# Attention stage: state gather moved to the odd chunk of each batch, PSUM ring uses renumbered, Vector and Pool steps reordered

A Trainium2 kernel in raw Bass, reviewed for correctness before it was run.

## The reference

~~~python
import numpy as np
import jax
import jax.numpy as jnp
def _softmax(x, axis=-1):
    return jax.nn.softmax(x, axis=axis)
def _gelu(x):
    return jax.nn.gelu(x, approximate=True)
def _silu(x):
    return jax.nn.silu(x)
def _sigmoid(x):
    return jax.nn.sigmoid(x)
def _layernorm(x, axis=-1, eps=1e-05):
    m = jnp.mean(x, axis=axis, keepdims=True)
    v = jnp.var(x, axis=axis, keepdims=True)
    return (x - m) / jnp.sqrt(v + eps)
def _scatter_add(tgt, idx, src, axis=0):
    return tgt.at[idx].add(src)
def _segment_sum(src, seg, n):
    return jax.ops.segment_sum(src, seg, n)
kernel_name = 'mk_flamingo_gated_d1_seqx_r4_81cfc3'
def setup_inputs(seed: int=0):
    np.random.seed(seed)
    _w = jnp.asarray
    def _rec_inputs():
        import jax
        import jax.numpy as jnp
        _rk = jax.random.key(seed)
        x = -0.0002928 + 1 * jax.random.normal(jax.random.fold_in(_rk, 1), (16, 256, 512), jnp.float32)
        _lenS = 256 - jax.random.randint(jax.random.fold_in(_rk, 7), (16,), 0, max(1, 256 // 4) + 1, jnp.int32)
        _lenS2 = 256 - jax.random.randint(jax.random.fold_in(_rk, 8), (16,), 0, max(1, 256 // 4) + 1, jnp.int32)
        _ctx_2048P = jax.random.normal(jax.random.fold_in(_rk, 11), (16, 16, 512), jnp.float32)
        _ctx_2048c = jax.random.dirichlet(jax.random.fold_in(_rk, 511), 0.3 * jnp.ones((16,), jnp.float32), (16, 256))
        _ctx_2048t = jnp.einsum('bsk,bkd->bsd', _ctx_2048c, _ctx_2048P)
        _ctx_2048t = _ctx_2048t * jax.lax.rsqrt(jnp.mean(jnp.square(_ctx_2048t)) + 1e-12) * 0.953939
        ctx_2048 = -1.39393e-06 + 0.999914 * (_ctx_2048t + 0.3 * jax.random.normal(jax.random.fold_in(_rk, 611), (16, 256, 512), jnp.float32))
        _g = jax.random.normal(jax.random.fold_in(_rk, 9001), (2, 1), jnp.float32)
        _g = jnp.sign(_g) * jnp.maximum(jnp.abs(_g), 1.0) + (_g == 0) * 1.0
        g_xattn = _g[0]
        g_ffn = _g[1]
        return (x, ctx_2048, g_xattn, g_ffn)
    x, ctx_2048, g_xattn, g_ffn = _rec_inputs()
    def _L0_xattn_setup():
        import jax, jax.numpy as jnp
        import numpy as np
        B, S, E, NH = (2, 256, 512, 16)
        DH = E // NH
        EPS = 1e-06
        def _mlstm_forward(q, k, v, Wi, bi, Wf, bf, ln_scale):
            b, s, e = q.shape
            nh = Wi.shape[1]
            dh = e // nh
            x = jnp.concatenate([q, k, v], axis=-1)
            ig = (x @ Wi + bi).transpose(0, 2, 1)[..., None]
            fg = (x @ Wf + bf).transpose(0, 2, 1)[..., None]
            split = lambda t: t.reshape(b, s, nh, dh).transpose(0, 2, 1, 3)
            qh, kh, vh = (split(q), split(k), split(v))
            log_f = jax.nn.log_sigmoid(fg)
            log_f_cum = jnp.concatenate([jnp.zeros((b, nh, 1, 1), q.dtype), jnp.cumsum(log_f, axis=2)], axis=2)
            fg_mat = log_f_cum - jnp.transpose(log_f_cum, (0, 1, 3, 2))
            ltr = jnp.tril(jnp.ones((s, s), dtype=bool))
            log_fg = jnp.where(ltr, fg_mat[:, :, 1:, 1:], -jnp.inf)
            log_D = log_fg + jnp.transpose(ig, (0, 1, 3, 2))
            max_log_D = jnp.max(log_D, axis=-1, keepdims=True)
            D = jnp.exp(log_D - max_log_D)
            qk = jnp.einsum('bhsd,bhtd->bhst', qh, kh) / jnp.sqrt(jnp.asarray(dh, q.dtype))
            C = qk * D
            normalizer = jnp.maximum(jnp.abs(C.sum(-1, keepdims=True)), jnp.exp(-max_log_D))
            Cn = C / (normalizer + EPS)
            h = jnp.einsum('bhst,bhtd->bhsd', Cn, vh)
            mu = h.mean(-1, keepdims=True)
            var = ((h - mu) ** 2).mean(-1, keepdims=True)
            hn = (h - mu) * jax.lax.rsqrt(var + EPS)
            hn = hn * ln_scale.reshape(1, nh, 1, dh)
            return hn.transpose(0, 2, 1, 3).reshape(b, s, e)
        key = jax.random.key(seed)
        ks = jax.random.split(key, 6)
        q = jax.random.normal(ks[0], (B, S, E), dtype=jnp.float32)
        k = jax.random.normal(ks[1], (B, S, E), dtype=jnp.float32)
        v = jax.random.normal(ks[2], (B, S, E), dtype=jnp.float32)
        Wi = jax.random.normal(ks[3], (3 * E, NH), dtype=jnp.float32) * 0.02
        bi = jax.random.normal(ks[4], (NH,), dtype=jnp.float32) * 0.1
        Wf = jax.random.normal(ks[5], (3 * E, NH), dtype=jnp.float32) * 0.02
        bf = jnp.linspace(3.0, 6.0, NH, dtype=jnp.float32)
        ln_scale = jnp.ones((E,), dtype=jnp.float32)
        return {'q': q, 'k': k, 'v': v, 'Wi': Wi, 'bi': bi, 'Wf': Wf, 'bf': bf, 'ln_scale': ln_scale}
    _L0_xattn_all = _L0_xattn_setup()
    _L0_xattn_in = {k: v for k, v in _L0_xattn_all.items() if k in ('Wi', 'bi', 'Wf', 'bf', 'ln_scale')}
    del _L0_xattn_all
    def _L0_ffn_setup():
        import jax, jax.numpy as jnp
        import numpy as np
        E = 16
        K = 2
        D = 512
        I = 352
        CAP = 256
        VOCAB = 32320
        key = jax.random.key(seed)
        ks = jax.random.split(key, 11)
        B, S = (4, 256)
        sd = 1.0 / np.sqrt(D)
        si = 1.0 / np.sqrt(I)
        return {'x': jax.random.normal(ks[0], (B, S, D), jnp.float32), 'input_ids': jax.random.randint(ks[1], (B, S), 0, VOCAB, dtype=jnp.int64), 'gate_w': jax.random.normal(ks[2], (E, D), jnp.float32) * sd, 'gate_b': jax.random.normal(ks[3], (E,), jnp.float32) * 0.01, 'W1': jax.random.normal(ks[4], (E, I, D), jnp.float32) * sd, 'W3': jax.random.normal(ks[5], (E, I, D), jnp.float32) * sd, 'W2': jax.random.normal(ks[6], (E, D, I), jnp.float32) * si, 'Ws1': jax.random.normal(ks[7], (I, D), jnp.float32) * sd, 'Ws3': jax.random.normal(ks[8], (I, D), jnp.float32) * sd, 'Ws2': jax.random.normal(ks[9], (D, I), jnp.float32) * si}
    _L0_ffn_all = _L0_ffn_setup()
    _L0_ffn_in = {k: v for k, v in _L0_ffn_all.items() if k in ('input_ids', 'gate_w', 'gate_b', 'W1', 'W3', 'W2', 'Ws1', 'Ws3', 'Ws2')}
    del _L0_ffn_all
    return {'x': x, 'ctx_2048': ctx_2048, 'g_xattn': g_xattn, 'g_ffn': g_ffn, 'L0_xattn_Wi': _L0_xattn_in['Wi'], 'L0_xattn_bi': _L0_xattn_in['bi'], 'L0_xattn_Wf': _L0_xattn_in['Wf'], 'L0_xattn_bf': _L0_xattn_in['bf'], 'L0_xattn_ln_scale': _L0_xattn_in['ln_scale'], 'L0_ffn_input_ids': _L0_ffn_in['input_ids'], 'L0_ffn_gate_w': _L0_ffn_in['gate_w'], 'L0_ffn_gate_b': _L0_ffn_in['gate_b'], 'L0_ffn_W1': _L0_ffn_in['W1'], 'L0_ffn_W3': _L0_ffn_in['W3'], 'L0_ffn_W2': _L0_ffn_in['W2'], 'L0_ffn_Ws1': _L0_ffn_in['Ws1'], 'L0_ffn_Ws3': _L0_ffn_in['Ws3'], 'L0_ffn_Ws2': _L0_ffn_in['Ws2']}
def reference(x, ctx_2048, g_xattn, g_ffn, L0_xattn_Wi, L0_xattn_bi, L0_xattn_Wf, L0_xattn_bf, L0_xattn_ln_scale, L0_ffn_input_ids, L0_ffn_gate_w, L0_ffn_gate_b, L0_ffn_W1, L0_ffn_W3, L0_ffn_W2, L0_ffn_Ws1, L0_ffn_Ws3, L0_ffn_Ws2):
    import jax
    import jax.numpy as jnp
    def _L0_xattn_ref(q, k, v, Wi, bi, Wf, bf, ln_scale):
        import jax, jax.numpy as jnp
        import numpy as np
        B, S, E, NH = (2, 256, 512, 16)
        DH = E // NH
        EPS = 1e-06
        def _mlstm_forward(q, k, v, Wi, bi, Wf, bf, ln_scale):
            b, s, e = q.shape
            nh = Wi.shape[1]
            dh = e // nh
            x = jnp.concatenate([q, k, v], axis=-1)
            ig = (x @ Wi + bi).transpose(0, 2, 1)[..., None]
            fg = (x @ Wf + bf).transpose(0, 2, 1)[..., None]
            split = lambda t: t.reshape(b, s, nh, dh).transpose(0, 2, 1, 3)
            qh, kh, vh = (split(q), split(k), split(v))
            log_f = jax.nn.log_sigmoid(fg)
            log_f_cum = jnp.concatenate([jnp.zeros((b, nh, 1, 1), q.dtype), jnp.cumsum(log_f, axis=2)], axis=2)
            fg_mat = log_f_cum - jnp.transpose(log_f_cum, (0, 1, 3, 2))
            ltr = jnp.tril(jnp.ones((s, s), dtype=bool))
            log_fg = jnp.where(ltr, fg_mat[:, :, 1:, 1:], -jnp.inf)
            log_D = log_fg + jnp.transpose(ig, (0, 1, 3, 2))
            max_log_D = jnp.max(log_D, axis=-1, keepdims=True)
            D = jnp.exp(log_D - max_log_D)
            qk = jnp.einsum('bhsd,bhtd->bhst', qh, kh) / jnp.sqrt(jnp.asarray(dh, q.dtype))
            C = qk * D
            normalizer = jnp.maximum(jnp.abs(C.sum(-1, keepdims=True)), jnp.exp(-max_log_D))
            Cn = C / (normalizer + EPS)
            h = jnp.einsum('bhst,bhtd->bhsd', Cn, vh)
            mu = h.mean(-1, keepdims=True)
            var = ((h - mu) ** 2).mean(-1, keepdims=True)
            hn = (h - mu) * jax.lax.rsqrt(var + EPS)
            hn = hn * ln_scale.reshape(1, nh, 1, dh)
            return hn.transpose(0, 2, 1, 3).reshape(b, s, e)
        return _mlstm_forward(q, k, v, Wi, bi, Wf, bf, ln_scale)
    def _L0_ffn_ref(x, input_ids, gate_w, gate_b, W1, W3, W2, Ws1, Ws3, Ws2):
        import jax, jax.numpy as jnp
        import numpy as np
        E = 16
        K = 2
        D = 512
        I = 352
        CAP = 256
        VOCAB = 32320
        shape = x.shape
        xt = x.reshape(-1, D)
        T = xt.shape[0]
        logits = xt.astype(jnp.float32) @ gate_w.astype(jnp.float32).T
        scores = jnp.sqrt(jax.nn.softplus(logits))
        _, idx = jax.lax.top_k(scores + gate_b, K)
        w = jnp.take_along_axis(scores, idx, axis=1)
        w = w / jnp.sum(w, axis=1, keepdims=True)
        e = idx.reshape(-1)
        onehot = jax.nn.one_hot(e, E, dtype=jnp.int32)
        pos = jnp.sum(onehot * (jnp.cumsum(onehot, axis=0) - 1), axis=1)
        valid = pos < CAP
        posc = jnp.where(valid, pos, 0)
        x_pairs = jnp.repeat(xt, K, axis=0)
        x_pairs = jnp.where(valid[:, None], x_pairs, 0.0)
        buf = jnp.zeros((E, CAP, D), xt.dtype).at[e, posc].add(x_pairs)
        g = jnp.einsum('ecd,eid->eci', buf, W1).astype(jnp.float32)
        u = jnp.einsum('ecd,eid->eci', buf, W3).astype(jnp.float32)
        h = (jax.nn.silu(g) * u).astype(xt.dtype)
        out = jnp.einsum('eci,edi->ecd', h, W2)
        y_pairs = out[e, posc] * (w.reshape(-1) * valid)[:, None]
        y = y_pairs.reshape(T, K, D).sum(axis=1)
        gs = jax.nn.silu((xt @ Ws1.T).astype(jnp.float32))
        us = (xt @ Ws3.T).astype(jnp.float32)
        shared = (gs * us).astype(xt.dtype) @ Ws2.T
        return (y + shared).astype(x.dtype).reshape(shape)
    x = x + jnp.tanh(g_xattn[0]) * _L0_xattn_ref(_layernorm(x, axis=-1), ctx_2048, ctx_2048, L0_xattn_Wi, L0_xattn_bi, L0_xattn_Wf, L0_xattn_bf, L0_xattn_ln_scale)
    x = x + jnp.tanh(g_ffn[0]) * _L0_ffn_ref(_layernorm(x, axis=-1), L0_ffn_input_ids, L0_ffn_gate_w, L0_ffn_gate_b, L0_ffn_W1, L0_ffn_W3, L0_ffn_W2, L0_ffn_Ws1, L0_ffn_Ws3, L0_ffn_Ws2)
    return x
_drawn_inputs = setup_inputs
def setup_inputs(seed=0):
    import zlib
    import numpy as np
    out = dict(_drawn_inputs(seed))
    spreads = {'L0_xattn_ln_scale': (1.0, 0.2)}
    factors = {'L0_xattn_bi': 64.0}
    for name, (base, spread) in spreads.items():
        noise = np.random.default_rng([zlib.crc32(name.encode()), seed]).standard_normal(out[name].shape)
        drawn = base * np.exp(spread * noise) if base else spread * noise
        out[name] = jnp.asarray(drawn.astype(out[name].dtype))
    for name, factor in factors.items():
        out[name] = (out[name] * factor).astype(out[name].dtype)
    return out
~~~

## The kernel before

This version passed the check below.

Parts that the change does not touch are left out, as marked.

~~~python
from contextlib import ExitStack
import numpy as np
import concourse.bass as bass
from concourse import mybir
F32 = mybir.dt.float32
F32R = mybir.dt.float32r
BF16 = mybir.dt.bfloat16
U32 = mybir.dt.uint32
ACT = mybir.ActivationFunctionType
ALU = mybir.AluOpType
AX = mybir.AxisListType
P = 128
B, S, D = 16, 256, 512
NH, DH = 16, 32
NT = B * S // P
DC = D // P
E, FI, CAP = 16, 352, 256
FC = -(-FI // P)
FLAST = FI - (FC - 1) * P
HB = B // 2
LN_EPS, CELL_EPS = 1e-5, 1e-6
SCALE = float(DH) ** -0.5
MASKED = -1e30
SMALL_E = 0.01
NOWHERE = 1.0e6
# ... lines 26 to 38 left out
class Pools:
    def __init__(self, nc, ctx):
        self.nc, self.ctx = nc, ctx
    def sb(self, name, shape, dt=F32):
        return self.ctx.enter_context(self.nc.sbuf_tensor(name, shape, dt))
    def ps(self, name, shape, dt=F32):
        return self.ctx.enter_context(self.nc.psum_tensor(name, shape, dt))
    def sem(self, name):
        return self.ctx.enter_context(self.nc.semaphore(name))
# ... lines 48 to 96 left out
def norm_project_stage(nc, g, d, first):
    tag = "g" if first else "r"
    PAIRS = B // 2
    with ExitStack() as ctx:
# ... lines 101 to 113 left out
        if first:
# ... lines 115 to 118 left out
            stored = [a.sem(f"{tag}_stored{k}") for k in range(2)]
            emptied = a.sem("g_emptied")
            later_in = a.sem("g_later_in")
        else:
            emptied = xt_ready
            zeros = a.sb("zeros", [P, D])
            zeroed, tables = a.sem("r_zeroed"), a.sem("r_tables")
# ... lines 126 to 140 left out
        def _(sp):
            if not first:
# ... lines 143 to 147 left out
                sp.wait_ge(tables, 16 * (NT // 8))
                return
            def load_x(p, s):
                load_rows(sp, g, d, p, s)
# ... lines 152 to 226 left out
        def _(pe):
            def turn(i, r):
                p, s = 2 * i + r, r % 2
                pe.wait_ge(xn_ready, p + 1)
                for k in range(2):
                    if r >= 1:
                        pe.wait_ge(emptied, 2 * p + k - 1)
                    for c in range(DC):
                        for j in range(2):
# ... lines 236 to 238 left out
            def project(i, r):
                p, s = 2 * i + r, r % 2
                for k in range(2):
                    n = 2 * p + k
                    pe.wait_ge(xt_ready, n + 1)
                    if first and k == 0:
                        pe.wait_ge(c_in[s], 16 * i + 16 * (r // 2 + 1))
                    if r >= 1:
# ... lines 247 to 276 left out
        def _(act):
# ... lines 278 to 280 left out
            def copy(i, r):
                p = 2 * i + r
                for k in range(2):
# ... lines 284 to 288 left out
                    if first:
                        nc.scalar.activation(g.qT_all[:, bass.ds(n * DC, DC), :], psT[k][:, :, :],
                                             ACT.Copy).then_inc(emptied, 1)
            def sums(i, r):
                p = 2 * i + r
# ... lines 294 to 314 left out
            def step(i, r, is_last):
                if first and r >= 1 and not is_last:
                    load_c(2 * i + r + 1, (r + 1) % 2)
                copy(i, r)
# ... lines 319 to 329 left out
def gate_stage(nc, g, d):
    with ExitStack() as ctx:
# ... lines 332 to 335 left out
        F = a.sb("gF", [P, 2, S])
        am = a.sb("gam", [P, 2, 2, S])
        M = a.sb("gM", [P, 2, S])
# ... lines 339 to 425 left out
                for w in range(2):
                    sp.dma_start(d.am[w].rearrange("q b h t -> (b h) q t")[k * P:(k + 1) * P], parts[:, k, w, :, :]).then_inc(saved, 16)
            sp.wait_ge(saved, 96)
def attention_stage(nc, g, d):
    with ExitStack() as ctx:
        a = Pools(nc, ctx)
        kT = [a.sb(f"kT{u}", [P, DC, S]) for u in range(2)]
        qst = [a.sb(f"qst{u}", [P, DC, S]) for u in range(2)]
        ctxs = [a.sb(f"ctxs{u}", [P, 2, D]) for u in range(2)]
        emb = a.sb("emb", [P, DC, P])
        qsc = a.sb("qsc", [P, DC, P])
        kkw = a.sb("kkw", [P, NH, DH])
        vals = a.sb("vals", [P, 2, NH, DH])
        aml, amr = g.aml, g.amr
        dec = [a.sb(f"dec{c}", [P, 4, 4, P]) for c in range(2)]
        state = a.sb("state", [P, DC, 4, DH])
        back_w = a.sb("back_w", [P, 4, DH + 1])
        outT = a.sb("outT", [P, DC, P])
        numc = [a.sb(f"numc{c}", [P, NH, DH]) for c in range(2)]
        sq = a.sb("sq", [P, NH, DH])
        sm = a.sb("sm", [P, 2, 5, NH])
        psQ = a.ps("psQ", [P, 4, 512])
        ring = [a.ps(f"ring{k}", [P, 512]) for k in range(2)]
        psO = a.ps("psO", [P, 2, 512])
        (filled, emptied, v_ready, qk_done, c_done, inter_done, back_done, sq_ready, o_taken, red_done, ve_ready,
         t_ready, kk_ready, qsc_ready, state_zero, weights_set, chain, pch) = map(
            a.sem, ["at_" + n for n in (
                "filled", "emptied", "v_ready", "qk_done", "c_done", "inter_done", "back_done", "sq_ready", "o_taken",
                "red_done", "ve_ready", "t_ready", "kk_ready", "qsc_ready", "state_zero", "weights_set", "chain",
                "pool")])
        ctx_in = [a.sem(f"at_ctx_in{u}") for u in range(2)]
        em_in = a.sem("at_em_in")
        kT_in = [a.sem(f"at_kT_in{u}") for u in range(2)]
        q_in = [a.sem(f"at_q_in{u}") for u in range(2)]
        am_in = [a.sem(f"at_am_in{c}") for c in range(2)]
        block = ctx.enter_context(nc.Block())
        R0, RPL, LOOPS = 3, 4, 7
        assert R0 + RPL * LOOPS + 1 == NT
        USES = 22
        FIRST = (2, 7, 12, 18, 23, 29, 34)
        LAST2, OUT, STATE = 0, 2, 3
        def next2(r):
            return 4 - r % 2 if r > 0 else 3
        def bank(r, j):
            return ring[(FIRST[r] + j) % 2]
        def uses(i, r, j):
            return USES * i + FIRST[r] + j
        def state_use(i, r):
            return uses(i, r, STATE if r > 0 else STATE - 1)
        def run(eng, chain_obj, per, step, drain):
            for r in range(R0):
                step(0, r, False)
            with eng.Fori(0, LOOPS) as i:
                if chain_obj:
                    chain_obj.enter(i, per)
                for r in range(R0, R0 + RPL):
                    step(i, r, False)
                if chain_obj:
                    chain_obj.leave(LOOPS)
            step(LOOPS, R0, True)
            drain(LOOPS, R0)
        def batch(i, r):
            return 2 * i + r // 2
        @block.sync
        def _(sp):
            def load_keys(b, u):
                sp.dma_start(kT[u][:, :, :], d.ctxT[bass.ds(b, 1)].rearrange("b (c p) t -> p (b c) t", p=P)).then_inc(kT_in[u], 16)
                sp.dma_start(qst[u][:, :, :], g.qT_all[:, bass.ds(b * DC, DC), :]).then_inc(q_in[u], 16)
            def load_ctx(b, u):
                sp.dma_start(ctxs[u][:, :, :], d.ctx[bass.ds(b, 1)].rearrange("b (c p) d -> p (b c) d", p=P)).then_inc(ctx_in[u], 16)
            def load_em(b):
                for k in range(4):
                    src = d.em[bass.ds(b, 1)].rearrange("b (g k) t -> k b g t", k=4)[k]
                    sp.dma_start(emb[32 * k:32 * k + 32, :, :], src.broadcast_to([32, DC, P])).then_inc(em_in, 16)
            def load_decay(b, c):
                lo = 32 * c
                sp.dma_start(aml[lo + 3:lo + 6, :, :], d.am[0][:, bass.ds(b, 1), :, c * P:(c + 1) * P].rearrange(
                    "q b h t -> q (b h) t")).then_inc(am_in[c], 16)
                sp.dma_start(amr[lo:lo + 3, :, :], d.am[1][:, bass.ds(b, 1), :, c * P:(c + 1) * P].rearrange(
                    "q b h t -> q (b h) t")).then_inc(am_in[c], 16)
            def decays_done(n):
                i, r = (0, n) if n < R0 else divmod(n - R0, RPL)
                return uses(i, r if n < R0 else r + R0, LAST2 + 1) + 1
            load_decay(0, 0)
            load_keys(0, 0)
            load_ctx(0, 0)
            load_decay(0, 1)
            load_em(0)
            load_ctx(1, 1)
            for b in range(1, B):
# ... lines 516 to 518 left out
                load_keys(b, b % 2)
                sp.wait_ge(filled, decays_done(2 * b - 2))
                load_decay(b, 0)
                sp.wait_ge(qsc_ready, b)
                load_em(b)
                if b + 1 < B:
                    sp.wait_ge(v_ready, 2 * b)
                    sp.wait_ge(kk_ready, b)
                    load_ctx(b + 1, (b + 1) % 2)
                sp.wait_ge(filled, decays_done(2 * b - 1))
                load_decay(b, 1)
        @block.tensor
        def _(pe):
            def ring_free(use):
                pe.wait_ge(emptied, use - 1)
            def decay(i, r, k, out):
                c = r % 2
# ... lines 536 to 541 left out
                nc.tensor.matmul(out[:, :], g.identb[:, :], g.causal[:, :, :].rearrange("p a t -> p (a t)"), start=False,
                                 stop=True, skip_group_check=True).then_inc(filled, 1)
            def queries(i, r):
                n, u, c = 4 * i + r, (r // 2) % 2, r % 2
# ... lines 546 to 554 left out
                last.then_inc(qk_done, 1)
            def values(i, r, out):
                b, c = batch(i, r), r % 2
                if c == 1:
                    pe.wait_ge(qsc_ready, b + 1)
                    for gg in range(4):
                        last = nc.tensor.matmul(out[:, gg * P:(gg + 1) * P], state[:, gg, :, :].rearrange("p h d -> p (h d)"),
                                                qsc[:, gg, :], start=(gg == 0), stop=False, skip_group_check=True)
                    last.then_inc(inter_done, 1)
                pe.wait_ge(v_ready, 2 * b + c + 1)
                for gg in range(4):
                    for k in range(4):
                        last = nc.tensor.matmul(out[32 * k:32 * k + 32, gg * P:(gg + 1) * P], vals[:, c, 4 * gg + k, :],
                                                dec[c][:, k, gg, :], start=(c == 0 and gg == 0), stop=True,
                                                skip_group_check=True)
                last.then_inc(filled, 1)
            def gather_state(i, r, out):
                b = batch(i, r)
                pe.wait_ge(kk_ready, b + 1)
                pe.wait_ge(v_ready, 2 * b + 1)
                for gg in range(4):
                    for k in range(4):
                        h = 4 * gg + k
                        last = nc.tensor.matmul(out[32 * k:32 * k + 32, gg * DH:(gg + 1) * DH], kkw[:, h, :],
                                                vals[:, 0, h, :], start=True, stop=True)
                last.then_inc(filled, 1)
            def back(i, r, out_use):
                n = 4 * i + r
                pe.wait_ge(emptied, out_use + 1)
                if r >= 1:
                    pe.wait_ge(o_taken, n)
                for gg in range(4):
                    at = (gg % 2) * 132
                    last = nc.tensor.matmul(psO[:, gg // 2, at:at + 132], outT[:, gg, :],
                                            back_w[:, :, :].rearrange("p k e -> p (k e)"), start=True, stop=True)
                last.then_inc(back_done, 1)
            def step(i, r, is_last):
                use = lambda j: uses(i, r, j)
                queries(i, r)
                for k in range(2):
                    ring_free(use(LAST2 + k))
                    decay(i, r, 2 + k, bank(r, LAST2 + k))
                if r >= 1:
                    ring_free(use(OUT))
                    values(i, r - 1, bank(r, OUT))
                if r % 2 == 0:
                    j = STATE if r > 0 else STATE - 1
                    ring_free(use(j))
                    gather_state(i, r, bank(r, j))
                if not is_last:
                    ring_free(use(next2(r)))
                    decay(i, r + 1, 0, bank(r, next2(r)))
                if r >= 1:
                    back(i, r - 1, use(OUT))
                if not is_last:
                    ring_free(use(next2(r) + 1))
                    decay(i, r + 1, 1, bank(r, next2(r) + 1))
            def drain(i, r):
                pe.wait_ge(c_done, 4 * NT)
                ring_free(uses(i, r, OUT + 1))
                values(i, r, bank(r, OUT + 1))
                back(i, r, uses(i, r, OUT + 1))
            for k in range(2):
                decay(0, 0, k, ring[k])
            pe.wait_ge(weights_set, 1)
            run(pe, None, 0, step, drain)
        @block.scalar
        def _(act):
            def exps(r, k, use, src):
                act.wait_ge(filled, use + 1)
                nc.scalar.activation(dec[r % 2][:, k, :, :].rearrange("p a t -> p (a t)"), src[:, :],
                                     ACT.Exp).then_inc(emptied, 1)
            def keep_output(use, src):
                act.wait_ge(filled, use + 1)
                nc.scalar.activation(outT[:, :, :].rearrange("p c t -> p (c t)"), src[:, :], ACT.Copy).then_inc(emptied, 1)
            def keep_state(use, src):
                act.wait_ge(filled, use + 1)
                for k in range(4):
                    last = nc.scalar.activation(state[32 * k:32 * k + 32, :, k, :],
                                                src[32 * k:32 * k + 32, 0:DC * DH].rearrange("p (g e) -> p g e", e=DH),
                                                ACT.Copy, scale=SCALE)
                last.then_inc(emptied, 1)
            def square(i, r):
                n = 4 * i + r
                act.wait_ge(back_done, n + 1)
                if r >= 1:
                    act.wait_ge(red_done, n)
                o = psO[:, :, 0:264].rearrange("p a (h e) -> p a h e", e=DH + 1)[:, :, :, 0:DH]
                nc.scalar.activation(sq[:, :, :].rearrange("p (a h) d -> p a h d", a=2), o, ACT.Square).then_inc(sq_ready, 1)
            def step(i, r, is_last):
                use = lambda j: uses(i, r, j)
                for k in range(2):
                    exps(r, 2 + k, use(LAST2 + k), bank(r, LAST2 + k))
                if r >= 1:
                    keep_output(use(OUT), bank(r, OUT))
                if r % 2 == 0:
                    j = STATE if r > 0 else STATE - 1
                    keep_state(use(j), bank(r, j))
                if not is_last:
                    for k in range(2):
                        exps(r + 1, k, use(next2(r) + k), bank(r, next2(r) + k))
                if r >= 1:
                    square(i, r - 1)
            def drain(i, r):
                keep_output(uses(i, r, OUT + 1), bank(r, OUT + 1))
                square(i, r)
            for k in range(2):
                exps(0, k, k, ring[k])
            act.wait_ge(state_zero, 1)
            run(act, None, 0, step, drain)
        @block.vector
        def _(dve):
            c_ = Chain(dve, chain)
            def tm(kind, i, r):
                return g.tmE[:, kind, bass.ds(batch(i, r) * NH, NH)].rearrange("p (a h) -> p a h", a=2)
            def weigh(i, r, k, use):
                n, c = 4 * i + r, r % 2
                dve.wait_ge(emptied, use + 1)
                if k == 0:
                    dve.wait_ge(qk_done, n + 1)
                dk = dec[c][:, k, :, :].rearrange("p a t -> p (a t)")
                nc.vector.scalar_tensor_tensor(out=dk, in0=psQ[:, k, :], scalar=SCALE, in1=dk,
                                               op0=ALU.mult, op1=ALU.mult).then_inc(c_done, 1)
            def take(i, r):
                n, c = 4 * i + r, r % 2
                v = sm[:, r % 2]
                dve.wait_ge(sq_ready, n + 1)
                o = psO[:, :, 0:264].rearrange("p a (h e) -> p a h e", e=DH + 1)
                total = o[:, :, :, DH]
                half = lambda k: v[:, k, :].rearrange("p (a h) -> p a h", a=2)
                nc.vector.tensor_tensor(numc[c][:, :, :].rearrange("p (a h) d -> p a h d", a=2), o[:, :, :, 0:DH],
                                        g.coef[:, :].rearrange("p (a h d) -> p a h d", a=2, d=DH), ALU.mult)
                c_.link(nc.vector.scalar_tensor_tensor(out=half(0), in0=total, scalar=-1.0, in1=tm(1 + c, i, r),
                                                       op0=ALU.mult, op1=ALU.max))
                c_.link(nc.vector.tensor_tensor(half(1), total, half(0), ALU.max))
                nc.vector.sem_inc(o_taken, 1)
                c_.link(nc.vector.tensor_scalar(v[:, 1, :], v[:, 1, :], CELL_EPS, None, ALU.add))
                nc.vector.scalar_tensor_tensor(out=v[:, 2, :], in0=v[:, 1, :], scalar=CELL_EPS, in1=v[:, 1, :],
                                               op0=ALU.mult, op1=ALU.mult)
                c_.link(nc.vector.tensor_reduce(v[:, 3, :], sq[:, :, :], AX.X, ALU.add))
                nc.vector.sem_inc(red_done, 1)
                nc.vector.scalar_tensor_tensor(out=v[:, 4, :], in0=v[:, 3, :], scalar=1.0 / DH, in1=v[:, 2, :],
                                               op0=ALU.mult, op1=ALU.add).then_inc(ve_ready, 1)
            def residual(i, r):
                n = 4 * i + r
                dve.wait_ge(t_ready, n + 1)
                x = g.xres[:, bass.ds(n, 1), :].rearrange("p a d -> p (a d)")
                nc.vector.tensor_tensor(x, x, numc[r % 2][:, :, :].rearrange("p h d -> p (h d)"), ALU.add)
            nc.vector.memset(state[:, :, :, :], 0.0).then_inc(state_zero, 1)
            def decay_use(i, r, k):
                if k >= 2:
                    return uses(i, r, LAST2 + k - 2)
                return uses(i, r - 1, next2(r - 1) + k) if r > 0 else k
            def step(i, r, is_last):
                for k in range(4):
                    weigh(i, r, k, decay_use(i, r, k))
                if r >= 2:
                    residual(i, r - 2)
                if r >= 1:
                    take(i, r - 1)
            def drain(i, r):
                residual(i, r - 1)
                take(i, r)
                residual(i, r)
            run(dve, c_, 4 * 4, step, drain)
        @block.gpsimd
        def _(pool):
            c_ = Chain(pool, pch)
            c_.link(nc.gpsimd.memset(back_w[:, :, :], -1.0 / DH))
            for pattern, base, sign, compare, fill in (
                    ([[-DH, 4], [-1, DH + 1]], 0, 1, ALU.not_equal, 1.0 - 1.0 / DH),
                    ([[-DH, 4], [0, DH + 1]], 0, 1, ALU.is_ge, 0.0),
                    ([[DH, 4], [0, DH + 1]], DH - 2, -1, ALU.is_ge, 0.0)):
                c_.link(nc.gpsimd.affine_select(out=back_w[:, :, :], in_=back_w[:, :, :], compare_op=compare, fill=fill,
                                                base=base, pattern=pattern, channel_multiplier=sign))
            c_.link(nc.gpsimd.memset(back_w[:, :, DH:DH + 1], 0.0))
            nc.gpsimd.affine_select(out=back_w[:, :, DH:DH + 1], in_=back_w[:, :, DH:DH + 1], compare_op=ALU.not_equal,
                                    fill=1.0, base=1 - DH, pattern=[[-DH, 4], [0, 1]],
                                    channel_multiplier=1).then_inc(weights_set, 1)
            c_.link(nc.gpsimd.memset(vals[:, :, :, DH - 1:DH], 1.0))
            def keys(i, r):
                b, u = batch(i, r), (r // 2) % 2
                pool.wait_ge(ctx_in[u], 16 * i + 16 * (r // 4 + 1))
                if r >= 2:
                    pool.wait_ge(emptied, state_use(i, r - 2) + 1)
                kw = g.tmE[:, 0, bass.ds(b * NH, NH)].rearrange("p (h o) -> p h o", o=1).broadcast_to([P, NH, DH])
                nc.gpsimd.tensor_tensor(kkw[:, :, :], ctxs[u][:, 0, :].rearrange("p (h d) -> p h d", d=DH), kw,
                                        ALU.mult).then_inc(kk_ready, 1)
            def lift_values(i, r, c):
                b, u = batch(i, r), (r // 2) % 2
                v = ctxs[u][:, c, :].rearrange("p (h d) -> p h d", d=DH)
                nc.gpsimd.tensor_tensor(vals[:, c, :, 0:DH - 1], v[:, :, 0:DH - 1],
                                        v[:, :, DH - 1:DH].broadcast_to([P, NH, DH - 1]), ALU.subtract).then_inc(v_ready, 1)
            def scale_queries(i, r):
                b, u = batch(i, r), (r // 2) % 2
                pool.wait_ge(q_in[u], 16 * i + 16 * (r // 4 + 1))
                pool.wait_ge(em_in, 128 * i + 64 * (r // 2 + 1))
                if r >= 2:
                    pool.wait_ge(inter_done, b)
                nc.gpsimd.tensor_tensor(qsc[:, :, :], qst[u][:, :, P:S], emb[:, :, :], ALU.mult).then_inc(qsc_ready, 1)
            def normalise(i, r):
                n = 4 * i + r
                v = sm[:, r % 2]
                pool.wait_ge(ve_ready, n + 1)
                c_.link(nc.gpsimd.tensor_tensor(v[:, 4, :], v[:, 4, :], g.neghalf[:, 0:NH], ALU.pow))
                nc.gpsimd.tensor_tensor(numc[r % 2][:, :, :], numc[r % 2][:, :, :],
                                        v[:, 4, :].rearrange("p (h o) -> p h o", o=1).broadcast_to([P, NH, DH]),
                                        ALU.mult).then_inc(t_ready, 1)
            keys(0, 0)
            lift_values(0, 0, 0)
            def step(i, r, is_last):
                if r >= 1:
                    normalise(i, r - 1)
                if r % 2 == 0:
                    lift_values(i, r, 1)
                    scale_queries(i, r)
                elif not is_last:
                    keys(i, r + 1)
                    lift_values(i, r + 1, 0)
            run(pool, c_, 4, step, normalise)
def routing_stage(nc, g, d):
    with ExitStack() as ctx:
        a = Pools(nc, ctx)
        ab, e, lu, mask, sp, score, sel, tmp, pos = [a.sb("rt_" + n, [P, NT, E]) for n in
                                                     ("ab", "e", "lu", "mask", "sp", "score", "sel", "tmp", "pos")]
        oh = a.sb("rt_oh", [P, 2, NT, E])
        chosen = a.sb("rt_chosen", [P, NT, E], BF16)
        tot, keep, upto = [a.sb("rt_" + n, [P, E, NT]) for n in ("tot", "keep", "upto")]
        top = a.sb("rt_top", [P, NT, 8])
        topi = a.sb("rt_topi", [P, NT, 8], U32)
        idx, gk, pk, ok, slot = [a.sb("rt_" + n, [P, 2, NT]) for n in ("idx", "gk", "pk", "ok", "slot")]
        den = a.sb("rt_den", [P, NT])
        ps_before = a.ps("rt_before", [P, NT, E])
        ps_total = a.ps("rt_total", [P, NT, E])
        chain, abs_ready, e_ready, sp_ready, score_ready, chosen_ready, counted = map(
            a.sem, ["rt_" + n for n in ("chain", "abs", "e_ready", "sp_ready", "score_ready", "chosen_ready", "counted")])
        w_high, gk_ready, pool_chain = a.sem("rt_w_high"), a.sem("rt_gk"), a.sem("rt_pool")
        picked = a.sb("rt_picked", [P, 2, NT, E])
        w_pieces = [(g.raw13[:, c, :], g.w13[0][:, c, :], g.w13[1][:, c, :]) for c in range(DC)]
        w_pieces += [(g.raw2[:, 0:FC - 1, :], g.w2[0][:, 0:FC - 1, :], g.w2[1][:, 0:FC - 1, :]),
                     tuple(w[0:FLAST, FC - 1, :] for w in (g.raw2, g.w2[0], g.w2[1]))]
        block = ctx.enter_context(nc.Block())
        @block.gpsimd
        def _(pool):
            for n, (whole, high, low) in enumerate(w_pieces):
                pool.wait_ge(w_high, n + 1)
                nc.gpsimd.tensor_tensor(low, whole, high.bitcast(F32), ALU.subtract)
            c = Chain(pool, pool_chain)
            pool.wait_ge(chosen_ready, 1)
            every = score[:, :, :].rearrange("p (o t) e -> p o t e", o=1).broadcast_to([P, 2, NT, E])
            c.link(nc.gpsimd.tensor_tensor(picked[:, :, :, :], every, oh[:, :, :, :], ALU.mult))
            n = E // 2
            while n > 1:
                c.link(nc.gpsimd.tensor_tensor(picked[:, :, :, 0:n], picked[:, :, :, 0:n], picked[:, :, :, n:2 * n], ALU.add))
                n //= 2
            nc.gpsimd.tensor_tensor(gk[:, :, :], picked[:, :, :, 0], picked[:, :, :, 1], ALU.add).then_inc(gk_ready, 1)
        @block.vector
        def _(dve):
            c = Chain(dve, chain)
# ... lines 814 to 911 left out
def ffn_part(nc, g, d, b, a, kind, prev):
    shared, sending, collecting = kind != "experts", kind == "send", kind == "collect"
    COUNT = HB if shared else E
    FIRST = HB if collecting else 0
# ... lines 916 to 921 left out
    BEFORE = {"send": 0, "experts": 16, "collect": 16 * (E + 1)}[kind]
# ... lines 923 to 959 left out
    END = (LOOPS, R0 + 1)
    def sync(sp, finish):
# ... lines 962 to 982 left out
        if shared:
            if sending:
                load_weights(sp, g, d, 0)
            if collecting:
# ... lines 987 to 990 left out
                def step(i, r, is_last):
                    q = 2 * i + r
                    if r >= 2:
                        leave(q + (FIRST - 2), 1, 2 * q - 1)
                    leave(q, 0, 2 * q if r >= 2 else q + 1)
                run(sp, step)
                q = 2 * END[0] + END[1]
                leave(q + (FIRST - 2), 1, 2 * q - 1)
                leave(q + (FIRST - 1), 1, 2 * q)
                for k in range(2):
                    sp.wait_ge(out_done[k], 16 * COUNT)
# ... lines 1002 to 1030 left out
    def tensor(pe, finish):
# ... lines 1032 to 1046 left out
        def hidden(i, r, m):
# ... lines 1048 to 1061 left out
            for v in range(2):
                for c in range(DC):
                    col = v * FI + m * P
                    for p, (wp, xp) in enumerate(((0, 0), (0, 1), (1, 0))):
                        last = nc.tensor.matmul(psH[m][0:n, v, :], w[wp][:, c, col:col + n], x[xp][:, c, :],
                                                start=(c == 0 and p == 0), stop=(c == DC - 1 and p == 2))
            last.then_inc(s["h_done"], 1)
        def back(i, r):
            q = 2 * i + r
            w, h = w2[wslot(r)], hs[r % 2]
# ... lines 1072 to 1078 left out
            for j in range(2):
# ... lines 1080 to 1083 left out
                for k in range(FC):
                    n = rows[k]
                    for p, (hp, wp) in enumerate(((0, 0), (0, 1), (1, 0))):
                        last = nc.tensor.matmul(psY[j][:, :], h[hp][0:n, k, j * P:(j + 1) * P], w[wp][0:n, k, :],
                                                start=(k == 0 and p == 0), stop=(k == FC - 1 and p == 2))
                last.then_inc(s["y_done"], 1)
        if shared:
# ... lines 1091 to 1094 left out
        def step(i, r, is_last):
# ... lines 1096 to 1100 left out
            if r >= 1:
                back(i, r - 1)
        run(pe, step)
        return lambda: back(END[0], END[1] - 1)
    def scalar(act, finish):
        def split_x(i, r):
# ... lines 1107 to 1138 left out
        def step(i, r, is_last):
            if not shared and r == 0:
                act.wait_ge(prev.s["h_done"], 3 * prev.COUNT)
                split13_high(i, 1)
            silu(i, r, 0)
            silu(i, r, 1)
            high(i, r, 0)
            if sending and is_last:
                part.after.split13_high(0, 0)
            if not is_last:
                split_x(i, r + 1)
            if not shared and r >= 1 and not is_last:
                split13_high(i, r + 1)
            silu(i, r, 2)
            high(i, r, 1)
            high(i, r, 2)
            if not shared or collecting and r == 0 and not is_last:
                split2(i, r)
            if not shared and r >= 1:
                stage(i, r - 1)
        run(act, step)
        return (lambda: None) if shared else (lambda: stage(END[0], END[1] - 1))
    def vector(dve, finish):
        ch = Chain(dve, s["chain"]) if collecting else None
        row = lambda t: g.xres[:, bass.ds(t, 1), :].rearrange("p a n -> p (a n)")
        def normed(out, t):
            return nc.vector.tensor_scalar(out, row(t), g.mu_all[:, bass.ds(t, 1)], g.rs_all[:, bass.ds(t, 1)],
                                           ALU.subtract, ALU.mult)
        def fetch(i, r):
# ... lines 1168 to 1172 left out
            for j in range(2):
                last = normed(xrows[r % 2][:, j, :], 2 * q + (2 * FIRST + j))
            last.then_inc(s["x_rows"], 1)
        def split_x(i, r):
# ... lines 1177 to 1197 left out
        def add(i, r):
            q = 2 * i + r
            for j in range(2):
                dve.wait_ge(s["y_done"], 2 * q + j + 1)
                x = row(2 * q + (2 * FIRST + j))
                nc.vector.scalar_tensor_tensor(out=x, in0=psY[j][:, :], scalar=g.tanh[:, 1:2], in1=x, op0=ALU.mult,
                                               op1=ALU.add).then_inc(s["y_taken"], 1)
# ... lines 1205 to 1224 left out
        if collecting:
            index(0, 0)
            index(FIRST, 1)
        if shared:
            fetch(0, 0)
# ... lines 1230 to 1233 left out
        def step(i, r, is_last):
            q = 2 * i + r
            if shared and not is_last:
                fetch(i, r + 1)
            if collecting and r >= 2:
                dve.wait_ge(s["y_taken"], 2 * q - 2)
                collect(q + (FIRST - 2), 1, q - 1)
                index(q + (FIRST - 1), 1)
            if not shared and r == 0:
                for c in range(DC):
                    split13_rest(i, 1, c)
# ... lines 1245 to 1251 left out
            gated(i, r, 1)
            if sending and is_last:
                for c in range(DC):
                    part.after.split13_rest(0, 0, c)
            if not is_last:
                split_x(i, r + 1)
            if not shared and r >= 1 and not is_last:
                for c in range(DC):
                    split13_rest(i, r + 1, c)
            if r == 0:
                gated(i, r, 2)
            if collecting:
                collect(q, 0, q + 1)
                index(q + FIRST if is_last else q + 1, 0)
            if r >= 1:
                gated(i, r, 2)
            if not shared or collecting and r == 0 and not is_last:
                split2(i, r)
            if shared and r >= 1:
                add(i, r - 1)
        def drain():
# ... lines 1273 to 1276 left out
            if collecting:
                dve.wait_ge(s["y_taken"], 2 * q)
                collect(q + (FIRST - 2), 1, q - 1)
                collect(q + (FIRST - 1), 0, q + 1)
        run(dve, step, ch if collecting else None, 2 * 2)
        return drain
    def gpsimd(pool, finish):
        last_row = pool.to_reg(E * CAP - 1) if shared else None
        hold = Chain(pool, s["hold"]) if shared else None
        def held():
            if not (isinstance(hold.base, int) and hold.base + hold.n == 0):
                pool.wait_ge(s["hold"], hold.base + hold.n)
            hold.n += 1
# ... lines 1290 to 1312 left out
        def step(i, r, is_last):
            q = 2 * i + r
            for m in range(FC):
                if sending and m < 2:
                    scatter(i, r, 2 * m)
                    scatter(i, r, 2 * m + 1)
                rest(i, r, m)
                if collecting and r >= 2 and m == 0:
                    gather(1, 2 * q + 1)
            if collecting:
# ... lines 1323 to 1329 left out
        run(pool, step, hold, 8 if sending else 4 if collecting else 0)
        return lambda: None
    part.split13_high, part.split13_rest = split13_high, split13_rest
    part.s, part.COUNT, part.shared, part.prev = s, COUNT, shared, prev
    part.sent_out = sent_out if sending else None
    part.y_out = y_out
    part.sync, part.tensor, part.scalar, part.vector, part.gpsimd = sync, tensor, scalar, vector, gpsimd
    return part
def ffn_stage(nc, g, d):
    with ExitStack() as ctx:
# ... lines 1340 to 1424 left out
def kernel(**inputs):
# ... lines 1426 to 1444 left out
    ins = {name: nc.dram_tensor(name, a.shape, _mybir.dt.from_np(a.dtype), kind="ExternalInput").ap()
           for name, a in arrays.items()}
    program(nc, ins)
    r = _run(nc, [arrays], core_ids=[0])
    return r.results[0]["out"]
class Dram:
    def __init__(self, ins, out, gt, am, em, disp, yexp):
# ... lines 1452 to 1456 left out
def program(nc, ins):
    out = nc.dram_tensor("out", (B, S, D), F32, kind="ExternalOutput").ap()
    gt = nc.dram_tensor("gates", (2, B, NH, S), F32, kind="Internal").ap()
    am = nc.dram_tensor("am", (2, 3, B, NH, S), BF16, kind="Internal").ap()
    em = nc.dram_tensor("em", (B, NH, P), F32, kind="Internal").ap()
    disp = nc.dram_tensor("disp", (E * CAP, D), F32, kind="Internal").ap()
    yexp = nc.dram_tensor("yexp", (E * CAP, D), F32, kind="Internal").ap()
    build(nc, Dram(ins, out, gt, am, em, disp, yexp))
~~~

## The change

The state that carries chunk 0 of a batch into chunk 1 is now gathered in the odd step, just before it is needed, so the even steps are shorter and `kkw` and `vals` are needed later. The ring's use numbers (`FIRST`, `next2`, the drain's use) follow the new order. Pool prepares keys and values before it normalises, guarded by waits on `filled`. The Vector engine takes the new output before it adds the older residual, so it waits less on Pool.

~~~diff
--- before.py
+++ after.py
@@ -461,18 +461,16 @@
         block = ctx.enter_context(nc.Block())
         R0, RPL, LOOPS = 3, 4, 7
         assert R0 + RPL * LOOPS + 1 == NT
         USES = 22
-        FIRST = (2, 7, 12, 18, 23, 29, 34)
+        FIRST = (2, 6, 12, 17, 23, 28, 34)
         LAST2, OUT, STATE = 0, 2, 3
         def next2(r):
-            return 4 - r % 2 if r > 0 else 3
+            return 3 + r % 2 if r > 0 else 2
         def bank(r, j):
             return ring[(FIRST[r] + j) % 2]
         def uses(i, r, j):
             return USES * i + FIRST[r] + j
-        def state_use(i, r):
-            return uses(i, r, STATE if r > 0 else STATE - 1)
         def run(eng, chain_obj, per, step, drain):
             for r in range(R0):
                 step(0, r, False)
             with eng.Fori(0, LOOPS) as i:
@@ -596,12 +594,11 @@
                     decay(i, r, 2 + k, bank(r, LAST2 + k))
                 if r >= 1:
                     ring_free(use(OUT))
                     values(i, r - 1, bank(r, OUT))
-                if r % 2 == 0:
-                    j = STATE if r > 0 else STATE - 1
-                    ring_free(use(j))
-                    gather_state(i, r, bank(r, j))
+                if r % 2 == 1:
+                    ring_free(use(STATE))
+                    gather_state(i, r, bank(r, STATE))
                 if not is_last:
                     ring_free(use(next2(r)))
                     decay(i, r + 1, 0, bank(r, next2(r)))
                 if r >= 1:
@@ -610,11 +607,11 @@
                     ring_free(use(next2(r) + 1))
                     decay(i, r + 1, 1, bank(r, next2(r) + 1))
             def drain(i, r):
                 pe.wait_ge(c_done, 4 * NT)
-                ring_free(uses(i, r, OUT + 1))
-                values(i, r, bank(r, OUT + 1))
-                back(i, r, uses(i, r, OUT + 1))
+                ring_free(uses(i, r, STATE + 1))
+                values(i, r, bank(r, STATE + 1))
+                back(i, r, uses(i, r, STATE + 1))
             for k in range(2):
                 decay(0, 0, k, ring[k])
             pe.wait_ge(weights_set, 1)
             run(pe, None, 0, step, drain)
@@ -646,18 +643,17 @@
                 for k in range(2):
                     exps(r, 2 + k, use(LAST2 + k), bank(r, LAST2 + k))
                 if r >= 1:
                     keep_output(use(OUT), bank(r, OUT))
-                if r % 2 == 0:
-                    j = STATE if r > 0 else STATE - 1
-                    keep_state(use(j), bank(r, j))
+                if r % 2 == 1:
+                    keep_state(use(STATE), bank(r, STATE))
                 if not is_last:
                     for k in range(2):
                         exps(r + 1, k, use(next2(r) + k), bank(r, next2(r) + k))
                 if r >= 1:
                     square(i, r - 1)
             def drain(i, r):
-                keep_output(uses(i, r, OUT + 1), bank(r, OUT + 1))
+                keep_output(uses(i, r, STATE + 1), bank(r, STATE + 1))
                 square(i, r)
             for k in range(2):
                 exps(0, k, k, ring[k])
             act.wait_ge(state_zero, 1)
@@ -707,15 +703,15 @@
                 return uses(i, r - 1, next2(r - 1) + k) if r > 0 else k
             def step(i, r, is_last):
                 for k in range(4):
                     weigh(i, r, k, decay_use(i, r, k))
+                if r >= 1:
+                    take(i, r - 1)
                 if r >= 2:
                     residual(i, r - 2)
-                if r >= 1:
-                    take(i, r - 1)
             def drain(i, r):
+                take(i, r)
                 residual(i, r - 1)
-                take(i, r)
                 residual(i, r)
             run(dve, c_, 4 * 4, step, drain)
         @block.gpsimd
         def _(pool):
@@ -735,15 +731,17 @@
             def keys(i, r):
                 b, u = batch(i, r), (r // 2) % 2
                 pool.wait_ge(ctx_in[u], 16 * i + 16 * (r // 4 + 1))
                 if r >= 2:
-                    pool.wait_ge(emptied, state_use(i, r - 2) + 1)
+                    pool.wait_ge(filled, uses(i, r - 1, STATE) + 1)
                 kw = g.tmE[:, 0, bass.ds(b * NH, NH)].rearrange("p (h o) -> p h o", o=1).broadcast_to([P, NH, DH])
                 nc.gpsimd.tensor_tensor(kkw[:, :, :], ctxs[u][:, 0, :].rearrange("p (h d) -> p h d", d=DH), kw,
                                         ALU.mult).then_inc(kk_ready, 1)
             def lift_values(i, r, c):
                 b, u = batch(i, r), (r // 2) % 2
                 v = ctxs[u][:, c, :].rearrange("p (h d) -> p h d", d=DH)
+                if c == 1 and r >= 2:
+                    pool.wait_ge(filled, uses(i, r, OUT) + 1)
                 nc.gpsimd.tensor_tensor(vals[:, c, :, 0:DH - 1], v[:, :, 0:DH - 1],
                                         v[:, :, DH - 1:DH].broadcast_to([P, NH, DH - 1]), ALU.subtract).then_inc(v_ready, 1)
             def scale_queries(i, r):
                 b, u = batch(i, r), (r // 2) % 2
@@ -762,16 +760,16 @@
                                         ALU.mult).then_inc(t_ready, 1)
             keys(0, 0)
             lift_values(0, 0, 0)
             def step(i, r, is_last):
-                if r >= 1:
-                    normalise(i, r - 1)
                 if r % 2 == 0:
                     lift_values(i, r, 1)
                     scale_queries(i, r)
                 elif not is_last:
                     keys(i, r + 1)
                     lift_values(i, r + 1, 0)
+                if r >= 1:
+                    normalise(i, r - 1)
             run(pool, c_, 4, step, normalise)
 def routing_stage(nc, g, d):
     with ExitStack() as ctx:
         a = Pools(nc, ctx)
~~~

## The check

The check is the build for the chip, then a run in the instruction-level simulator with its race detector on. The run must end, and the outputs must be finite and agree with the reference within bounds. The ways it can end:

A. it passes
B. a data race: two accesses to the same memory (SBUF, PSUM or DRAM) that nothing orders, a PSUM bank conflict among them
C. a semaphore race: a wait that different increments can meet, or an increment or clear that is not ordered with a wait and can change what the wait sees
D. deadlock or hang: instructions wait on each other for ever, whether the build finds the cycle, the simulator stops, or the run times out
E. NaN or inf turns up in an output or on the way
F. wrong values: finite, but they differ from the reference by more than the check allows
G. a read of memory that was never written or still holds another tile's data, or an access out of bounds
H. the build refuses the kernel: no space, an operand or instruction that the hardware rules do not allow, or a check of the builder such as low-precision accumulation
I. the chip stops the program with an error

## The review, before the run

**Ring numbering.** Step 0 has 4 uses. Odd steps have 6 (LAST2 0–1, OUT 2, STATE 3, next 4–5) and later even steps have 5. This gives 2, 6, 12, 17, 23, 28, 34, and 39 = 17 + 22, so `FIRST`, `next2` and `USES` agree. 22 is even, so bank parity holds over trips. `decay_use` for r = 3 gives 22i+15+k, which equals the previous trip's r = 6 value, 22(i-1)+37+k.

**`kkw` and `vals[:, 0]`, Pool against PE.** `keys(i, r+1)` waits `filled >= uses(i, r, STATE) + 1`. That covers the gather and the earlier OUT use of the same step, hence both readers of `vals[:, 0]`. Safe.

**`vals[:, 1]`.** With `normalise` moved last, the old ordering is lost. The new wait `filled >= uses(i, r, OUT) + 1` covers `values(r-1)`. Safe.

**`numc`, `sm`.** `take(r-1)` reuses the parity of r-3. `residual(r-3)` has already waited on its `t_ready` in Vector step r-1. Safe, and so is the drain order. Links per trip are unchanged (16 and 4).

**`dec`, `outT`, `sq`, `psO`.** `keep_output` still precedes `exps(r+1)`. `back_done`, `red_done` and `o_taken` are unchanged. Safe.

**Deadlock.** Pool step r waits on PE step r's OUT or STATE use. Those need Pool work only from step r-2 or earlier. The SP loads need Pool step 2b-2 before PE step 2b. No cycle found.

**`state`, ACT writes and PE reads.** This place deserves the least trust. `keep_state` writes `state`, and `values` with c == 1 reads it as the stationary operand. `values` itself waits only on `qsc_ready` and `v_ready`, both from Pool. ACT's write is therefore ordered only by the ring waits.

- Inside the run, the state is gathered in odd step r at use F+3 and read in step r+1 at use F+8. `ring_free(use(OUT))` waits `emptied >= F+7`, so uses up to F+6 are done. Safe.
- The overwrite by the next `keep_state` is safe too, because ACT's `keep_output` of the previous step waited for the reading matmuls.
- The last chunk is n = 31 (i = 7, r = 3), which is odd, so the final step now gathers a state. F = 22·7 + 17 = 171, so OUT is 173, STATE is 174 and the drain's use is 175.
- `ring_free(uses(i, r, STATE + 1))` waits `emptied >= use - 1 = 174`, which means uses 0..173 are emptied. The state's copy is use 174, and finishing it raises `emptied` to 175. The ring wait protects the same bank two uses back, not the neighbouring use.

No other wait closes this gap:

- `back(i, r - 1, use(OUT))` waits `emptied >= 174`, which is `keep_output` only.
- `pe.wait_ge(c_done, 4 * NT)` comes from `weigh`, whose last wait is `emptied >= 173`.
- `qsc_ready >= 16` and `v_ready >= 32` come from Pool step 30.

PE may therefore start `state[:, gg, :, :]` against `qsc` while ACT is still executing the four `ACT.Copy` writes of batch 15's state. The Trainium skill, "Trainium Architecture — The Big Picture", says that engines run in parallel and synchronise only through semaphores, so program text gives no order here. The old code gathered the state in step 30, a whole step earlier, and its drain was covered.

The Vector engine's `c_done` may arrive late enough that the values come out right in practice. The accesses remain unordered, and a race detector reports that. A wait for `emptied >= uses(i, r, STATE) + 1` before the drain's `values` would close it.

**Shapes and numerics.** Operands and arithmetic are unchanged. No new uninitialised read appears, since `state` is zeroed under `state_zero`.

Chances: A 7%, B 84%, C 2%, D 2%, E 0.5%, F 3%, G 0.5%, H 0.5%, I 0.5%.

Forecast: B

## The result

The version failed with a data race.

~~~text
RaceCondition: Single-core race (core 0)
WRITE(numc0) without proper synchronization with prior op READ(numc0) which is DVE instruction #186, but this WRITE is only synchronized with DVE instructions through #184.
Prior Instruction I-2538 : DVE TensorTensor wait:S[at_t_ready]>=1 out=[dt.float32@xres_set:[[16384, 128], [1, 512]]] in=[dt.float32@xres_set:[[16384, 128], [1, 512]], dt.float32@numc0_set:[[512, 128], [1, 512]]] op=AluOpType.add 
Current Instruction I-2570 : DVE TensorTensor wait:S[at_sq_ready]>=R[DVE_tmp_2567] out=[dt.float32@numc0_set:[[512, 128], [1, 512]]] in=[dt.float32@psO_set:[[1024, 128], [512, 2], [33, 8], [1, 32]], dt.float32@coef_set:[[512, 128], [1, 512]]] op=AluOpType.mult 
~~~

## The repair

A later version passed the same check. Against the failing version:

~~~diff
--- before.py
+++ after.py
@@ -442,22 +442,22 @@
         back_w = a.sb("back_w", [P, 4, DH + 1])
         outT = a.sb("outT", [P, DC, P])
         numc = [a.sb(f"numc{c}", [P, NH, DH]) for c in range(2)]
         sq = a.sb("sq", [P, NH, DH])
         sm = a.sb("sm", [P, 2, 5, NH])
         psQ = a.ps("psQ", [P, 4, 512])
         ring = [a.ps(f"ring{k}", [P, 512]) for k in range(2)]
         psO = a.ps("psO", [P, 2, 512])
         (filled, emptied, v_ready, qk_done, c_done, inter_done, back_done, sq_ready, o_taken, red_done, ve_ready,
-         t_ready, kk_ready, qsc_ready, state_zero, weights_set, chain, pch) = map(
+         x_done, t_ready, kk_ready, qsc_ready, state_zero, weights_set, chain, pch) = map(
             a.sem, ["at_" + n for n in (
                 "filled", "emptied", "v_ready", "qk_done", "c_done", "inter_done", "back_done", "sq_ready", "o_taken",
-                "red_done", "ve_ready", "t_ready", "kk_ready", "qsc_ready", "state_zero", "weights_set", "chain",
+                "red_done", "ve_ready", "x_done", "t_ready", "kk_ready", "qsc_ready", "state_zero", "weights_set", "chain",
                 "pool")])
         ctx_in = [a.sem(f"at_ctx_in{u}") for u in range(2)]
         em_in = a.sem("at_em_in")
         kT_in = [a.sem(f"at_kT_in{u}") for u in range(2)]
         q_in = [a.sem(f"at_q_in{u}") for u in range(2)]
         am_in = [a.sem(f"at_am_in{c}") for c in range(2)]
         block = ctx.enter_context(nc.Block())
         R0, RPL, LOOPS = 3, 4, 7
         assert R0 + RPL * LOOPS + 1 == NT
@@ -602,19 +602,19 @@
                     ring_free(use(next2(r)))
                     decay(i, r + 1, 0, bank(r, next2(r)))
                 if r >= 1:
                     back(i, r - 1, use(OUT))
                 if not is_last:
                     ring_free(use(next2(r) + 1))
                     decay(i, r + 1, 1, bank(r, next2(r) + 1))
             def drain(i, r):
                 pe.wait_ge(c_done, 4 * NT)
-                ring_free(uses(i, r, STATE + 1))
+                pe.wait_ge(emptied, uses(i, r, STATE) + 1)
                 values(i, r, bank(r, STATE + 1))
                 back(i, r, uses(i, r, STATE + 1))
             for k in range(2):
                 decay(0, 0, k, ring[k])
             pe.wait_ge(weights_set, 1)
             run(pe, None, 0, step, drain)
         @block.scalar
         def _(act):
             def exps(r, k, use, src):
@@ -669,18 +669,20 @@
                 if k == 0:
                     dve.wait_ge(qk_done, n + 1)
                 dk = dec[c][:, k, :, :].rearrange("p a t -> p (a t)")
                 nc.vector.scalar_tensor_tensor(out=dk, in0=psQ[:, k, :], scalar=SCALE, in1=dk,
                                                op0=ALU.mult, op1=ALU.mult).then_inc(c_done, 1)
             def take(i, r):
                 n, c = 4 * i + r, r % 2
                 v = sm[:, r % 2]
                 dve.wait_ge(sq_ready, n + 1)
+                if r >= 2:
+                    dve.wait_ge(x_done, n - 1)
                 o = psO[:, :, 0:264].rearrange("p a (h e) -> p a h e", e=DH + 1)
                 total = o[:, :, :, DH]
                 half = lambda k: v[:, k, :].rearrange("p (a h) -> p a h", a=2)
                 nc.vector.tensor_tensor(numc[c][:, :, :].rearrange("p (a h) d -> p a h d", a=2), o[:, :, :, 0:DH],
                                         g.coef[:, :].rearrange("p (a h d) -> p a h d", a=2, d=DH), ALU.mult)
                 c_.link(nc.vector.scalar_tensor_tensor(out=half(0), in0=total, scalar=-1.0, in1=tm(1 + c, i, r),
                                                        op0=ALU.mult, op1=ALU.max))
                 c_.link(nc.vector.tensor_tensor(half(1), total, half(0), ALU.max))
                 nc.vector.sem_inc(o_taken, 1)
@@ -689,19 +691,20 @@
                                                op0=ALU.mult, op1=ALU.mult)
                 c_.link(nc.vector.tensor_reduce(v[:, 3, :], sq[:, :, :], AX.X, ALU.add))
                 nc.vector.sem_inc(red_done, 1)
                 nc.vector.scalar_tensor_tensor(out=v[:, 4, :], in0=v[:, 3, :], scalar=1.0 / DH, in1=v[:, 2, :],
                                                op0=ALU.mult, op1=ALU.add).then_inc(ve_ready, 1)
             def residual(i, r):
                 n = 4 * i + r
                 dve.wait_ge(t_ready, n + 1)
                 x = g.xres[:, bass.ds(n, 1), :].rearrange("p a d -> p (a d)")
-                nc.vector.tensor_tensor(x, x, numc[r % 2][:, :, :].rearrange("p h d -> p (h d)"), ALU.add)
+                nc.vector.tensor_tensor(x, x, numc[r % 2][:, :, :].rearrange("p h d -> p (h d)"),
+                                        ALU.add).then_inc(x_done, 1)
             nc.vector.memset(state[:, :, :, :], 0.0).then_inc(state_zero, 1)
             def decay_use(i, r, k):
                 if k >= 2:
                     return uses(i, r, LAST2 + k - 2)
                 return uses(i, r - 1, next2(r - 1) + k) if r > 0 else k
             def step(i, r, is_last):
                 for k in range(4):
                     weigh(i, r, k, decay_use(i, r, k))
                 if r >= 1:
~~~

## Which parts matter

Each of these was run through the same check:

- only the part of the repair at lines 451 to 454 (from `t_ready, kk_ready, qsc_ready, state_zero, weights_set, chain, pch) = m`) of the failing version: failed with a data race, as before
- only the part of the repair at lines 611 to 611 (from `ring_free(uses(i, r, STATE + 1))`) of the failing version: failed with a data race, as before
- the repair without its part at lines 611 to 611 (from `ring_free(uses(i, r, STATE + 1))`) of the failing version: failed with a data race ("RaceCondition: Single-core race (core 0) / READ(state) without proper synchronization with prior op WRITE(state) which is Activation instruction #336, but this READ is only synchronized with Activation instructions through #335. / Prior Instruction I-2467 : ACT Activation wait:S[at_filled]>=175 out=[dt.float32@state_set:[[512, 32], [128, 4], [1, 32]]] in=[dt.float32@ring0_set:[[512, 32], [1, 128]], 0, 0.1767766952966369, 0] func=ActivationFunctionType.Copy ")
- the repair without its part at lines 678 to 678 (from `o = psO[:, :, 0:264].rearrange("p a (h e) -> p a h e", e=DH + 1)`) of the failing version: failed with a data race, as before
- the repair without its part at lines 698 to 698 (from `nc.vector.tensor_tensor(x, x, numc[r % 2][:, :, :].rearrange("p h d ->`) of the failing version: deadlocked ("DeadlockException: Deadlock detected! / simulate(): machine quiescent with 34 timeline(s) still parked — deadlock: /   core 0 I-1330: parked on SemWait { wait: SyncWait { sync_type: semaphore, id: 148, ant_name: Some("at_qsc_ready"), wait_mode: sem_ge_imm, wait_value: Some(3), wait_reg: None }, receive_overhead_ns: 0 }")

## Why

**The fault.** The change moves `take(i, r - 1)` ahead of `residual(i, r - 2)` in the Vector step. `residual(k)` reads `numc[k % 2]`, and `take(k + 2)` overwrites the same buffer one step later. Nothing waits for that read to finish.

The printed wait `S[at_t_ready]>=1` is `residual(0, 0)`, which ends prologue step 2. `take(i, 2)` is the first take in the loop body, hence its register wait. It writes `numc[0]`, so on the first trip the pair is `residual(0)` and `take(2)`.

**Where the order was.** The message counts order as a prefix: a wait covers a Vector instruction and all earlier ones.

- Old code: `residual(0)`, then `take(1)`, whose last operation increments `ve_ready`. Pool's `normalise(1)` waits for it and increments `t_ready`. `residual(1)` waits for that, and `take(2)` came after `residual(1)`. The wait covered `residual(0)` by accident of order.
- New code: step 2 runs `take(1)`, then `residual(0)`. Step 3 runs four `weigh` calls, then `take(2)`, and only then `residual(1)`.

Before its write, `take(2)` waits on `sq_ready`. ACT's `square(2)` has waited for `red_done >= 2`, which `take(1)` raised just before its `ve_ready` operation.

With `residual(0)` at #186 and the `ve_ready` operation at #185, that reaches #184, as the message says. The `weigh` waits shown concern `emptied` and `qk_done`.

**What removes it.** `.then_inc(x_done, 1)` on the residual and `dve.wait_ge(x_done, n - 1)` in `take`. `residual(n - 2)` is residual number n - 1, so the count is exact. This is a completion semaphore and a real cure. Leaving out the wait gives the same race.

Leaving out the increment deadlocks, and the code accounts for it:

- Vector stops in `take(2)` at `x_done >= 1`, which nothing raises any more.
- Its `ve_ready` increment lies later in `take(2)`, so Pool stops in `normalise(2)` at the end of its step 3.
- `scale_queries(0, 4)`, the third `qsc_ready` increment, is in Pool step 4.
- The reported wait for 3 fits `sp.wait_ge(qsc_ready, b)` with b = 3. Lines 516 to 518 are left out, so this match is likely, not proved.

The declarations only create the semaphore; alone they change nothing.

**A second fault.** The drain line `ring_free(uses(i, r, STATE + 1))` waits for `emptied >= 174`, while the state copy is use 174 and needs 175. The repair without line 611 fails on `state`, with the ACT copy waiting `filled>=175`.

The repaired `pe.wait_ge(emptied, uses(i, r, STATE) + 1)` asks for 175 and cures it. This line has nothing to do with the `numc` message: alone, it leaves that race. The `numc` pair comes on the first trip and the `state` pair only in the drain, which explains which was reported first.

**Not settled.** The `Chain` class is left out, as are some PE waits. Restoring only the old Vector order together with line 611 should also remove both races; not run.

## On a chip

For the printed `numc` pair no harm is shown: it is a write after a read on one engine with four `weigh` instructions between, and the Trainium skill's "VectorE: DVE Perf Modes" measured only the read-after-write case, where one intervening operation removed the staleness. The `state` race is between ACT and PE, which that skill's architecture page says run in parallel and synchronise only through semaphores, so an early PE could read unfinished state and give wrong values for the last chunk. No run shows that timing happening.

## The review in hindsight

The letter is right and the `state` race it named is real: the run without line 611 shows it, and the review's proposed wait is the one the repair uses. It was not the first failure, and the review declared the buffer that failed first safe.

The wrong step is "`residual(r-3)` has already waited on its `t_ready` in Vector step r-1. Safe, and so is the drain order." That wait shows that Pool finished writing `numc` before the residual read it. It says nothing about the residual's own read finishing before the next `take` writes. Program order on one engine was taken as enough.

The code showed the gap: `residual` had no `then_inc`, and the swap put the next `t_ready` wait behind the write instead of before it. Asking which later increment follows the residual and is waited for before `take` would have found none in the code shown. The drain arithmetic, 174 against 175, was sound.

## What to carry to other kernels

When two calls on one engine are swapped, look for orderings that the old sequence gave for free: a wait that used to stand before a write may now stand after it. For each reused buffer, name the increment that the last read, or an engine instruction that completes after it, raises on completion, and the wait on it before the next write, even when both are on the same engine (there an explicit drain between them serves too). A wait that admits a reader does not show that the reader has finished. When a producer moves later in a pipeline, recheck the drain too: a ring wait for two uses back does not cover the use just before.
